# A change to a kernel

A Trainium2 kernel in raw Bass. Each change is traced through the code before it is run; then its result is given, and at the end why.

## The inputs

From the reference program:

~~~python
kernel_name = 'mk_gnn_preln_d2_gnn_r32_62fa8a'
~~~

The reference program's inputs, by name, type and shape:

~~~text
x: float32 [1250, 128]
src: int32 [20000]
dst: int32 [20000]
edge_attr_4: float32 [20000, 4]
L0_gnn_W: float32 [128, 128]
L0_gnn_b_W: float32 [128]
L0_gnn_a_src: float32 [128]
L0_gnn_a_dst: float32 [128]
L0_gnn_a_b: float32 [1]
L0_gnn_res_W: float32 [128, 128]
L0_gnn_res_b: float32 [128]
L0_gnn_Wi: float32 [384, 128]
L0_gnn_Wh_g: float32 [384, 128]
L0_gnn_bi: float32 [384]
L0_gnn_bh: float32 [384]
L1_gnn_W_edge: float32 [4, 128, 128]
L1_gnn_b_edge: float32 [4, 128]
L1_gnn_W_ih: float32 [384, 128]
L1_gnn_W_hh: float32 [384, 128]
L1_gnn_b_ih: float32 [384]
L1_gnn_b_hh: float32 [384]
~~~

## The kernel

This version passes the check below. Parts that the changes do not touch are left out, as marked.

~~~python
# ... lines 1 to 5 stand in the diff
ALU = mybir.AluOpType
ACT = mybir.ActivationFunctionType
AX = mybir.AxisListType
F32 = mybir.dt.float32
F16 = mybir.dt.float16
BF16 = mybir.dt.bfloat16
F8 = mybir.dt.float8e4
I32 = mybir.dt.int32
U16 = mybir.dt.uint16
P = 128
# ... lines 16 to 19 left out
NT = -(-N // P)
NP = NT * P
LAST = N - (NT - 1) * P
ET = -(-E // P)
EFULL = E // P
# ... lines 25 to 30 stand in the diff
SUB = WIN // 2
NW = NP // WIN
NS = NP // SUB
ETP = -(-ET // GROUP) * GROUP
assert ETP % LANE_PART == 0 and ETP % SLOW == 0
SLOTS = NW * ETP
KIND_0 = 31
CELLS = NT * WIN
HALF = CELLS // 2
# ... lines 40 to 45 left out
CHUNKS = ((0, 256), (256, 256), (512, 192), (704, 192), (896, 192), (1088, N - 1088))
NC1 = len(CHUNKS)
NG = NC1 // 2
RARE = 4
NSLOT = 26
SLOT_0 = ET - NSLOT
RARE_SPANS = ((0, 16), (13, NSLOT))
# ... lines 53 to 67 left out
B_W, A_SRC, A_DST, B_RES, B_GI, B_GH, B_IH, B_HH, B_EDGE, NB = 0, 1, 2, 3, 4, 7, 10, 13, 16, 20
def build(nc, x, src, dst, attr, W, b_W, a_src, a_dst, a_b, res_W, res_b, Wi, Wh_g, bi, bh,
          W_edge, b_edge, W_ih, W_hh, b_ih, b_hh, out):
    with ExitStack() as ctx:
        def sb(name, shape, dt):
            return ctx.enter_context(nc.sbuf_tensor(name, shape, dt))
# ... lines 74 to 77 left out
        def sems(tag, names):
            return namedtuple("Semaphores", names)(*(sem(tag + n) for n in names.split()))
        ident = sb("ident", [P, P], F32)
        diff = sb("diff", [P, P], F32)
        ones = sb("ones", [P, P], F32)
        iota = sb("iota", [P, CELLS], F16)
# ... lines 84 to 88 left out
        zero16 = sb("zero16", [P, HALF], BF16)
        power = sb("power", [P, NT], F32)
        few = sb("few", [P, 1], F32)
        ident16 = sb("ident16", [P, P], F16)
        a_rows = sb("a_rows", [P, P], F32)
        far = sb("far", [P, 1], F32)
        store = sb("store", [P, ETP * P], BF16)
        used = [0]
        def carve(shape, dt, size):
            lo, n = used[0], size * int(np.prod(shape))
            used[0] += n
            assert used[0] <= 2 * ETP * P
            v = store[:, lo // 2:(lo + n) // 2]
# ... lines 102 to 107 left out
        tmp_i = carve([4, 2, P], I32, 4)
        src_r = carve([2, P], I32, 4)
        dst_r = carve([2, P], I32, 4)
# ... lines 111 to 115 left out
        lane_hot = carve([P, ETP], BF16, 2)
        used[0] = 0
        m16 = [carve([NT, TYPES, 2, P], F16, 2) for q in range(2)]
        win_lo = sb("win_lo", [P, 2], F32)
        win_hi = sb("win_hi", [P, 2], F32)
        below = sb("below", [P, 2, NS], F32)
# ... lines 122 to 133 stand in the diff
        packed = digit_words[:, 0]
        full = digit_words[:].rearrange("p a n -> p (a n)")[:, 0:4 * TYPES * P].bitcast(F32).rearrange(
            "p (u n) -> p u n", u=2)
        tallies = sb("tallies", [P, 5 * NT * P], BF16)
        count = tallies[:, 0:2 * NT * P].bitcast(F32)
        excess = tallies[:, 2 * NT * P:3 * NT * P]
# ... lines 140 to 153 left out
        absent, s_rows, exp_a, exp_b = (scores[:, q] for q in range(4))
# ... lines 155 to 161 left out
        lane_no = exp_b[:, 0:P * LANE_PART // 2].bitcast(F16).rearrange("p (l k) -> p l k", l=P)
# ... lines 163 to 185 left out
        attn = sb("attn", [P, NT, P], F32)
# ... lines 187 to 208 left out
        by_type = spare[:, at:at + 2 * (TYPES + 1) * ETP].bitcast(F32)
        total = sb("total", [P, 2], F32)
# ... lines 211 to 215 left out
        slot_f = w_gat[:, 0:2 * NSLOT].rearrange("p (a u) -> p a u", a=2)
        slot_row = w_gat[:, 2 * NSLOT:3 * NSLOT].bitcast(I32)
        slot_dst = w_gat[:, 3 * NSLOT:3 * NSLOT + NHOT]
        slot_i = [b[:, q * NSLOT:(q + 1) * NSLOT].bitcast(I32) for b, n in ((diff, 4), (b_cols, 3)) for q in range(n)]
        slot_hot = tallies[:, 0:NHOT * RARE_W].bitcast(F16).rearrange("p (u d) -> p u d", u=NHOT)
# ... lines 221 to 227 stand in the diff
        big = ps("big", [P, 4, 512])
        small = ps("small", [P, 4, 512])
        psA, psB, psC, psD = (small[:, q] for q in range(4))
# ... lines 231 to 242 stand in the diff
        X = sems("x_", "ps sum stats mv var rstd norm hn hT_ps hT")
        F = sems("f_", "ps out")
        M = sems("m_", "rows index hots even odd near far")
        V = sems("v_", "total total_ps verdict general")
        Z = sems("z_", "plain flat lift bent start weights cells slot pair window counts sums kept biased zero nodes nodes_sb taken")
        table_rows = [nc.dram_tensor(f"messages_{q}", (TYPES * NP, 2 * P), F16) for q in range(2)]
        block = ctx.enter_context(nc.Block())
        def fwin(f):
            return f.rearrange("p (i d) -> p i d", i=NT)
        def there(n):
# ... lines 253 to 267 stand in the diff
            return (n * 2 + half) * ETP + k * SLOW + u
        def cell_banks(layer, k):
            pair = k % 2 if layer == 1 else (0, 0, 1, 0, 1)[k]
            return ((big[:, 2], big[:, 3]), (psB, psC))[pair]
# ... lines 272 to 278 left out
        def gather_bank(s, c):
            lo = start(1, c) - start(1, c // 2 * 2)
            return (psD, psA)[(NG * s + c // 2) % 2][:, lo:lo + width(1, c)]
        def nodes_bank(c):
            return big[:, c, 0:CH] if c < 2 else psA[:, 0:CH]
        @block.sync
        def _(sp):
            rest = EFULL - P
            sp.wait_ge(C.pads, 4)
# ... lines 288 to 302 left out
            def message_rows(s):
                for i in range(NT):
                    sp.wait_ge(T.lo, NT * s + i + 1)
# ... lines 306 to 324 left out
        def _(pool):
            g = nc.gpsimd
            g.memset(dst_r, PAD_DST).then_inc(C.pads, 1)
            g.memset(src_r[:, 1], 0).then_inc(C.pads, 1)
            g.memset(attr_r[:, 1], 0.0).then_inc(C.pads, 1)
            g.memset(xn[:, NT - 1], 0.0).then_inc(C.pads, 1)
            kw = dict(allow_small_or_imprecise_dtypes=True)
            g.iota(diff[:], pattern=[[1, P]], base=0, channel_multiplier=-1, **kw).then_inc(C.iota, 1)
            g.iota(iota_w[:], pattern=[[1, NS]], base=0, channel_multiplier=0, **kw).then_inc(C.iota, 1)
            g.iota(base_w[:], pattern=[[CELLS, NW]], base=0, channel_multiplier=0, **kw).then_inc(C.iota, 1)
            g.iota(row_up[:], pattern=[[P, 2]], base=1, channel_multiplier=1, **kw).then_inc(C.iota, 1)
            g.iota(row_down[:], pattern=[[-P, 2]], base=2 * P, channel_multiplier=-1, **kw).then_inc(C.iota, 1)
            g.iota(iota[:], pattern=[[1, CELLS]], base=0, channel_multiplier=0, **kw).then_inc(C.iota, 1)
            g.memset(zero16[:], 0.0).then_inc(C.const, 1)
            g.memset(power[:], -0.5).then_inc(C.const, 1)
# ... lines 340 to 345 stand in the diff
            pool.wait_ge(C.const, 5)
            norm_scale()
            pool.wait_ge(S0.bias_sb, 1)
            pool.wait_ge(E1.sq, 1)
# ... lines 350 to 353 left out
            g.tensor_tensor(edge_sq[:], edge_sq[:], edge_b[:], ALU.add).then_inc(E1.link, 1)
            pool.wait_ge(E1.link, 2)
            g.tensor_tensor(edge_q[:, 0:2], edge_sq[:, 0:2], edge_sq[:, 2:4], ALU.add).then_inc(E1.link, 1)
            pool.wait_ge(E1.link, 3)
            g.tensor_tensor(edge_q[:, 2:3], edge_q[:, 0:1], edge_q[:, 1:2], ALU.add).then_inc(E1.link, 1)
            pool.wait_ge(E1.link, 4)
            g.tensor_scalar(edge_q[:, 2:3], edge_q[:, 2:3], 1e-30, None, ALU.add).then_inc(E1.link, 1)
# ... lines 361 to 363 left out
            g.tensor_tensor(edge_b[:], be, edge_up[:, 0:1].to_broadcast([P, TYPES]), ALU.mult).then_inc(E1.bias, 1)
# ... lines 365 to 368 left out
            def slow_cells(n, J):
                pool.wait_ge(Z.window, 2 * n + 1)
# ... lines 371 to 401 left out
        def _(act):
            a = nc.scalar
            a.dma_start(wn[:, W_GAT], W).then_inc(L.w0, 16)
            a.dma_start(brow[B_W:B_W + 1], b_W.rearrange("(a d) -> a d", a=1)).then_inc(L.bias, 16)
            a.dma_start(brow[A_SRC:A_SRC + 1], a_src.rearrange("(a d) -> a d", a=1)).then_inc(L.bias, 16)
            a.dma_start(brow[A_DST:A_DST + 1], a_dst.rearrange("(a d) -> a d", a=1)).then_inc(L.bias, 16)
            a.dma_start(brow[B_RES:B_RES + 1], res_b.rearrange("(a d) -> a d", a=1)).then_inc(L.bias, 16)
            for v, at in ((bi, B_GI), (bh, B_GH), (b_ih, B_IH), (b_hh, B_HH)):
                a.dma_start(brow[at:at + 3], v.rearrange("(a d) -> a d", d=P)).then_inc(L.bias, 16)
            a.dma_start(ab_col[:], a_b.rearrange("(a b) -> a b", a=1).to_broadcast([P, 1])).then_inc(L.ab, 16)
            a.dma_start(wn[:, W_RES], res_W).then_inc(L.w1, 16)
            a.dma_start(brow[B_EDGE:B_EDGE + TYPES], b_edge).then_inc(L.bias, 16)
            for v, at, s in ((Wi, W_GI, L.w2), (Wh_g, W_GH, L.w3)):
                a.dma_start(wn[:, at:at + 3], v.rearrange("(g o) d -> o g d", o=P)).then_inc(s, 16)
            act.wait_ge(C.iota, 6)
            a.copy(lane_no, iota[:, 0:P].unsqueeze(2).to_broadcast([P, P, LANE_PART])).then_inc(C.lane_no, 1)
            act.wait_ge(S0.lanes_T, 1)
            a.copy(lanes16[:], big[:, 3, 0:ETP]).then_inc(S0.lanes16, 1)
            a.copy(fields[:, 0], big[:, 3, 0:ETP])
            act.wait_ge(S0.fields_T, 1)
            a.copy(fields[:, 2], psD[:, 0:ETP]).then_inc(S0.fields, 1)
            a.copy(fields[:, 1], psC[:, 0:ETP]).then_inc(S0.fields, 1)
            def layernorm_relu(tiles):
                for i in tiles:
                    last = a.activation(hn[:, i], xn[:, i], ACT.Relu, bias=nmr[:, i:i + 1],
# ... lines 427 to 441 stand in the diff
                    act.wait_ge(K.probs, n)
                a.activation(count[:], smallf[:, 0:NP], ACT.Copy, accum_out=total).then_inc(K.counted, 1)
            def excesses(n):
                act.wait_ge(K.counted, n + 1)
                if n > 0:
                    act.wait_ge(K.excess, n)
                a.activation(excess[:], count[:], ACT.Relu, bias=few[:, 0:1],
                             accum_out=excess_sum[:, n:n + 1]).then_inc(K.excess, 1)
            def slow_absences(J):
                act.wait_ge(K.countT, NT + J + 1)
                act.wait_ge(K.exps, J)
                a.activation(absent[:], smallf[:, 0:NP], ACT.Relu, bias=far[:, 0:1], scale=-FAR).then_inc(K.absent, 1)
            def slow_exponentials(J):
                act.wait_ge(Z.bent, J + 1)
                act.wait_ge(K.shift, J + 1)
                act.wait_ge(K.probT, NT + J)
                a.activation(exp_a[:], bent[:], ACT.Exp, bias=shift_col[:, 0:1]).then_inc(K.exps, 1)
# ... lines 459 to 463 left out
            def attn_out(n, J):
                act.wait_ge(K.recip, n + 1)
                a.activation(attn[:, bass.ds(J, 1)].rearrange("p a d -> p (a d)"), psD[:, 0:P], ACT.Copy,
                             scale=denom_r[:, 0:1]).then_inc(K.attn, 1)
# ... lines 468 to 483 stand in the diff
            act.wait_ge(S0.w_T, 1)
            a.copy(w_gat[:, 0:P], psA[:, 0:P])
            a.copy(wT[:, W_RES], psA[:, P:2 * P]).then_inc(S0.w_sb, 1)
            a.copy(bcol[:], psA[:, 2 * P:2 * P + NB]).then_inc(S0.bias_sb, 1)
            act.wait_ge(C.const, 5)
            act.wait_ge(S0.bias_sb, 1)
            a.activation(b_cols[:], ones[:], ACT.Copy, scale=bcol[:, B_W:B_W + 1]).then_inc(S0.b_cols, 1)
            act.wait_ge(C.ident, 1)
            a.activation(b_diag[:], ident[:], ACT.Copy, scale=bcol[:, B_W:B_W + 1]).then_inc(S0.b_diag, 1)
# ... lines 493 to 498 left out
            a.activation(dst_bias[:], proj[:, 3:4], ACT.Identity, bias=ab_col[:, 0:1])
            a.activation(a_rows[:], ones[:], ACT.Copy, scale=proj[:, 0:1]).then_inc(S0.folded, 1)
            for k in range(3):
                act.wait_ge(S0.w_T, 2 + k)
                a.copy(wT[:, 2 + 4 * k:6 + 4 * k], big[:, k].rearrange("p (m o) -> p m o", o=P)).then_inc(S0.w_sb, 1)
            act.wait_ge(S0.norm, 1)
# ... lines 505 to 510 stand in the diff
            a.copy(Wh[:, 0:9, 0:P].rearrange("p (b i) o -> p b i o", b=3), tiles3[:, :, :, 0:P])
            a.copy(Wh[:, 9, 0:P], psD[:, 0:P]).then_inc(S0.Wh, 1)
            a.activation(s_dst[:, 0:9].rearrange("p (b i) -> p b i", b=3), tiles3[:, :, :, P], ACT.Identity,
                         bias=dst_bias[:, 0:1])
            a.activation(s_dst[:, 9:10], psD[:, P:P + 1], ACT.Identity, bias=dst_bias[:, 0:1])
            a.activation(s_src[:, 0:9].rearrange("p (b i) -> p b i", b=3), tiles3[:, :, :, P + 1], ACT.Identity,
                         bias=proj[:, 2:3])
            a.activation(s_src[:, 9:10], psD[:, P + 1:P + 2], ACT.Identity, bias=proj[:, 2:3]).then_inc(S0.s_dst, 1)
# ... lines 519 to 524 left out
            a.activation(s_rows[:], smallf[:, 0:NP], ACT.Identity, bias=proj[:, 2:3]).then_inc(S0.s_rows, 1)
            turn(1)
            act.wait_ge(S0.s_fall, 1)
            a.activation(rise[:], s_rows[:], ACT.Exp, bias=s_back[:, 0:1], scale=RISE)
# ... lines 529 to 535 left out
            a.activation(wn[:, W_EDGE:NWT], wn[:, W_EDGE:NWT], ACT.Copy, scale=edge_up[:, 0:1]).then_inc(E1.wide, 1)
            act.wait_ge(E1.bias, 1)
# ... lines 538 to 547 left out
            def attention_in(g, c):
# ... lines 549 to 551 left out
                a.activation(aS[:, g % 2], big[:, c % 2, 0:CH], ACT.Identity,
                             bias=bcol[:, B_RES:B_RES + 1]).then_inc(G.aS, 1)
# ... lines 554 to 577 left out
            def second_h(y, c):
                act.wait_ge(X.hT_ps, y + 1)
                a.copy(h1[:, c * CH:(c + 1) * CH], big[:, c % 2, 0:CH]).then_inc(X.hT, 1)
# ... lines 581 to 628 left out
            def slow_counts(n):
                act.wait_ge(Z.window, 2 * n + 3)
# ... lines 631 to 643 left out
            def slow_step(s, parity):
                with act.Fori(0, NT) as J:
                    with act.Fori(0, TYPES) as t:
# ... lines 647 to 650 left out
                        a.copy(o[:, bass.ds(t * NP + J * P, P)], psB[:, 0:P]).then_inc(Z.kept, 1)
# ... lines 652 to 659 left out
            with act.If(flag):
# ... lines 661 to 666 left out
                a.activation(s_flat[:], s_rows[:], ACT.Copy, scale=SLOPE).then_inc(Z.flat, 1)
# ... lines 668 to 687 left out
        def _(dve):
            v = nc.vector
            n = [0]
            def link(ins):
                n[0] += 1
                ins.then_inc(S0.chain, 1)
                dve.wait_ge(S0.chain, n[0])
            dve.wait_ge(C.iota, 6)
            v.tensor_scalar(ident[:], diff[:], 0.0, None, ALU.is_equal).then_inc(C.ident, 1)
            v.tensor_scalar(ident16[:], diff[:], 0.0, UNIT, ALU.is_equal, ALU.mult).then_inc(C.ident16, 1)
            v.memset(far[:], FAR).then_inc(C.free, 1)
# ... lines 699 to 718 left out
            v.tensor_reduce(best80[:], psA[0:2 * NS, 0:2 * P], AX.X, ALU.max).then_inc(S0.best, 1)
# ... lines 720 to 726 left out
            link(v.tensor_scalar(fields_r[:, 1], notb[:, 0], float(BASE - 1), 1.0, ALU.mult, ALU.add))
            link(v.scalar_tensor_tensor(fields_r[:, 1], notb[:, 1], float(BASE ** 2 - BASE), fields_r[:, 1],
                                        ALU.mult, ALU.add))
            v.scalar_tensor_tensor(fields_r[:, 1], notb[:, 2], float(BASE ** 3 - BASE ** 2), fields_r[:, 1],
                                   ALU.mult, ALU.add).then_inc(S0.rows, 1)
# ... lines 732 to 737 left out
            last.then_inc(S0.stats, 1)
            def edge_scales():
                dve.wait_ge(E1.bound, 1)
                up, down = edge_up[:].bitcast(I32), edge_down[:, 0:1].bitcast(I32)
# ... lines 742 to 772 stand in the diff
            dve.wait_ge(C.lane_no, 1)
            for k in range(0, ETP, LANE_PART):
                last = v.tensor_tensor(lane_hot[:, :, k:k + LANE_PART],
                                       lanes16[:, k:k + LANE_PART].unsqueeze(1).to_broadcast([P, P, LANE_PART]),
                                       lane_no[:], ALU.is_equal)
            last.then_inc(S0.lanes, 1)
            def gate_biases():
                dve.wait_ge(S0.bias_sb, 1)
                for l, (gi, gh) in enumerate(((B_GI, B_GH), (B_IH, B_HH))):
                    link(v.tensor_tensor(gb[:, l, 0:2], bcol[:, gi:gi + 2], bcol[:, gh:gh + 2], ALU.add))
# ... lines 783 to 804 stand in the diff
                v.tensor_scalar(nibbles[:, 0, :, n * P:(n + 1) * P], pk, LOW_NIBBLES, None, ALU.bitwise_and)
                v.tensor_scalar(nibbles[:, 1, :, n * P:(n + 1) * P], pk, 4, LOW_NIBBLES,
                                ALU.logical_shift_right, ALU.bitwise_and).then_inc(K.digits, 1)
            def weigh(n):
                dve.wait_ge(K.counted, n + 1)
                if n == 0:
                    dve.wait_ge(S0.s_gain, 1)
                if n >= 2:
                    dve.wait_ge(K.probT, n - 1)
                v.scalar_tensor_tensor((exp_a, exp_b)[n % 2], rise[:], floors[:, n:n + 1], count[:], ALU.max,
                                       ALU.mult).then_inc(K.probs, 1)
            def slow_row_max(J):
                dve.wait_ge(K.absent, J + 1)
                dve.sem_inc(Z.taken, 1)
                v.tensor_tensor_reduce(masked[:], s_rows[:], absent[:], 1.0, LOWEST, ALU.subtract, ALU.max,
                                       top_col[:, 0:1]).then_inc(K.rowmax, 1)
                dve.wait_ge(K.rowmax, J + 1)
                sd = s_dst[:, bass.ds(J, 1)]
                v.scalar_tensor_tensor(bent[:], masked[:], s_lift[:, bass.ds(J, 1)], s_flat[:], ALU.add,
                                       ALU.max).then_inc(Z.bent, 1)
                v.scalar_tensor_tensor(logit_col[:], top_col[:], s_low[:, 0:1], sd, ALU.max, ALU.add).then_inc(K.logit, 1)
                dve.wait_ge(K.logit, J + 1)
# ... lines 827 to 830 left out
                v.scalar_tensor_tensor(shift_col[:], sd, SLOPE, lmax_col[:], ALU.mult,
                                       ALU.subtract).then_inc(K.shift, 1)
            def slow_weigh(J):
                dve.wait_ge(K.exps, J + 1)
                dve.wait_ge(K.counted, NT + J + 1)
                v.scalar_tensor_tensor(exp_a[:], exp_a[:], CEIL, count[:], ALU.min, ALU.mult).then_inc(K.probs, 1)
            def reciprocals(n):
                dve.wait_ge(K.agg, n + 1)
                v.tensor_scalar(denom[:], psD[:, P:P + 1], 1e-30, None, ALU.max).then_inc(K.denom, 1)
                dve.wait_ge(K.denom, n + 1)
# ... lines 841 to 866 stand in the diff
                    gate_biases()
                    dve.wait_ge(S0.s_rows, 1)
                    v.tensor_reduce(s_peak[:], s_rows[:], AX.X, ALU.max).then_inc(S0.s_peak, 1)
                    dve.wait_ge(S0.s_peak, 1)
                    v.tensor_scalar(s_back[:], s_peak[:], -RISE, None, ALU.mult)
                    v.tensor_scalar(floors[:], s_dst[:], s_peak[:, 0:1], -RISE, ALU.add, ALU.mult)
                    link(v.tensor_scalar(s_up[:], s_src[:], s_peak[:, 0:1], SLOPE, ALU.subtract, ALU.mult))
# ... lines 874 to 878 left out
            def totals():
                dve.wait_ge(K.counted, NT)
                dve.wait_ge(K.excess, NT)
                v.tensor_scalar(verdict[:, 2:3], rare_up[:, 0, 0:1], float(SLOT_0 + RARE_SPANS[0][1]), None, ALU.is_gt)
                for q, (lo, _) in enumerate(RARE_SPANS):
                    v.tensor_scalar(verdict[:, 3 + q:4 + q], rare_up[:, 1, q:q + 1], 2.0 * P - (SLOT_0 + lo), None,
                                    ALU.is_gt)
                v.tensor_reduce(total[:, 0:1], count_sum[:], AX.X, ALU.add)
                link(v.tensor_reduce(total[:, 1:2], excess_sum[:], AX.X, ALU.add))
                v.scalar_tensor_tensor(total[:, 1:2], s_top[:], -SLOPE * SPREAD, total[:, 1:2], ALU.is_lt,
                                       ALU.add).then_inc(V.total, 1)
# ... lines 890 to 895 left out
            def cell_front(layer, g, q, k, w, first=False):
# ... lines 897 to 904 left out
                v.scalar_tensor_tensor(vv[:, q, 0:w], cell_banks(layer, k)[1][:, 0:w], gb[:, layer, 2:3], uu[:, 0:w],
                                       ALU.add, ALU.add).then_inc(G.vv, 1)
            def cell_back(layer, lo, g, q, w):
# ... lines 908 to 910 left out
                v.tensor_tensor(dd[:, 0:w], h[:, cs], nn[:, q, 0:w], ALU.subtract).then_inc(G.dd, 1)
# ... lines 912 to 916 left out
                v.scalar_tensor_tensor(h1[:, cs], ee[:, 0:w], 0.5, nn[:, q, 0:w], ALU.mult,
                                       ALU.add).then_inc(G.h, 1)
# ... lines 919 to 922 left out
            def layer_sum(y, c):
                i = slice(2 * c, 2 * c + 2)
                dve.wait_ge(X.ps, y + 1)
                v.tensor_tensor(x1[:, i], xn[:, i], nodes_bank(c).rearrange("p (i d) -> p i d", d=P),
                                ALU.add).then_inc(X.sum, 1)
# ... lines 928 to 931 left out
            def variances(y, c):
# ... lines 933 to 938 left out
                v.tensor_scalar(var_e[:, i], mv[:, i, 1], EPS, None, ALU.add).then_inc(X.var, 1)
# ... lines 940 to 943 left out
            def features_in(s, i):
                n = NT * s + i
                dve.wait_ge(T.ps, n + 1)
                if n >= 2:
                    dve.wait_ge(T.lo, n - 1)
                v.tensor_tensor(full[:, i % 2], big[:, i % 2], edge_rows[:], ALU.add).then_inc(T.full, 1)
            def split_lo(s, i):
                dve.wait_ge(T.hi, NT * s + i + 1)
                v.tensor_tensor(m16[s % 2][:, i, :, 1], full[:, i % 2].rearrange("p (t o) -> p t o", t=TYPES),
                                m16[s % 2][:, i, :, 0], ALU.subtract).then_inc(T.lo, 1)
            def rare_slots():
                dve.wait_ge(S0.s_rows, 1)
                cell, sixths, fifths, window, lane, tile, kind = slot_i
# ... lines 957 to 972 left out
                v.scalar_tensor_tensor(slot_row, slot_f[:, 0], float(TYPES), kind, ALU.mult, ALU.add).then_inc(M.index, 1)
            def rare_hots(q):
                lo, end = RARE_SPANS[q]
# ... lines 976 to 1033 left out
            def slow_hots(n, kind):
                dve.wait_ge(Z.cells, n + 1)
                dve.sem_inc(Z.taken, 1)
                for half in range(2):
                    with dve.Fori(0, ETP // SLOW) as k:
                        for u in range(SLOW):
                            dve.wait_ge(Z.slot, slow_edges(n, half, k, u) + 1)
# ... lines 1041 to 1043 left out
                            v.tensor_scalar(lane_slot[:, u], iota[:, 0:P],
                                            fields[:, 0, bass.ds(SLOW * k + u, 1)], None,
                                            ALU.is_equal).then_inc(Z.pair, 1)
            def outputs(c):
                dve.wait_ge(F.ps, c + 1)
                v.tensor_tensor(xn[:, 2 * c:2 * c + 2], x1[:, 2 * c:2 * c + 2],
                                big[:, c % 2, 0:CH].rearrange("p (i d) -> p i d", d=P), ALU.add).then_inc(F.out, 1)
# ... lines 1051 to 1110 left out
            def slow_messages_in(c, g, q):
                dve.wait_ge(G.a_ps, g + 1)
                dve.wait_ge(G.gates, g - 1)
                v.scalar_tensor_tensor(aS[:, q], psA[:, 0:CH], edge_down[:, 1:2], biasT[:, c * CH:(c + 1) * CH],
                                       ALU.mult, ALU.add).then_inc(G.aS, 1)
            def slow_step(s, parity):
# ... lines 1117 to 1119 left out
                dve.sem_inc(Z.taken, 1)
                with dve.Fori(0, NT) as J:
                    with dve.Fori(0, TYPES) as t:
# ... lines 1123 to 1126 left out
                        v.scalar_tensor_tensor(biasT[:, bass.ts(J, P)], psB[:, P:2 * P],
                                               bcol[:, bass.ds(B_EDGE + t, 1)], biasT[:, bass.ts(J, P)],
                                               ALU.mult, ALU.add).then_inc(Z.biased, 1)
# ... lines 1130 to 1137 left out
            with dve.If(flag):
# ... lines 1139 to 1143 left out
                v.memset(by_type[:, TYPES * ETP:], 1.0).then_inc(Z.weights, 1)
# ... lines 1145 to 1170 left out
        def _(pe):
            t_ = nc.tensor
            mm = t_.matmul
            pe.wait_ge(C.ident, 1)
# ... lines 1175 to 1184 left out
            t_.transpose(psB[0:1, 0:2 * NS], best80[:], ident[0:2 * NS, 0:2 * NS]).then_inc(S0.best_T, 1)
# ... lines 1186 to 1194 left out
            pe.wait_ge(L.bias, 16 * 9)
# ... lines 1196 to 1199 left out
            t_.transpose(psA[:, 2 * P:2 * P + NB], brow[:], ident[0:NB, 0:NB]).then_inc(S0.w_T, 1)
# ... lines 1201 to 1208 left out
            mm(psA[:, 0:2], wn[:, W_GAT], bcol[:, A_SRC:A_DST + 1], start=True, stop=True, skip_group_check=True)
            mm(psA[:, 2:4], b_cols[:], bcol[:, A_SRC:A_DST + 1], start=True, stop=True,
               skip_group_check=True).then_inc(S0.proj_ps, 1)
            pe.wait_ge(S0.table, 1)
            pe.wait_ge(S0.fields, 2)
            pe.wait_ge(S0.proj, 1)
            pe.wait_ge(S0.hn, 1)
            for i in range(NT):
                last = t_.transpose(smallf[:, i * P:(i + 1) * P], hn[:, i], ident[:])
# ... lines 1218 to 1221 left out
            for i in range(NT):
                o = small[:, i // 3, i % 3 * (P + 2):(i % 3 + 1) * (P + 2)]
                mm(o, hT[:, i * P:(i + 1) * P], w_gat[:], start=True, stop=False, skip_group_check=True)
                last = mm(o[:, 0:P], ones[:], b_diag[:], start=False, stop=True, skip_group_check=True)
            last.then_inc(S0.Wh_ps, 1)
            def score_rows():
                pe.wait_ge(S0.Wh, 1)
                pe.wait_ge(S0.s_dst, 1)
# ... lines 1230 to 1257 stand in the diff
                    pe.wait_ge(K.probsb, n - 1)
                else:
                    pe.wait_ge(S0.s_rows, 1)
                for i in range(NT):
                    for q in range(TYPES):
                        last = mm(smallf[:, i * P:(i + 1) * P], A8[:, q // 2, i, n * P:(n + 1) * P, q % 2], ident16[:],
                                  start=(q == 0), stop=(q == TYPES - 1), skip_group_check=True)
                last.then_inc(K.countT, 1)
            def prob_turn(n, counted):
                pe.wait_ge(K.probs, n + 1)
                if not isinstance(n, int):
                    pe.wait_ge(K.absent, counted - NT)
                pe.wait_ge(K.counted, counted)
                e = exp_b if isinstance(n, int) and n % 2 else exp_a
                for i in range(NT):
                    last = t_.transpose(smallf[:, i * P:(i + 1) * P], e[:, i * P:(i + 1) * P], ident[:])
                last.then_inc(K.probT, 1)
            def aggregate(n):
                pe.wait_ge(K.probsb, n + 1)
                if later(n):
                    pe.wait_ge(K.attn, n)
                for i in range(NT):
                    last = mm(psD[:, 0:P + 1], probT[:, i * P:(i + 1) * P], Wh[:, i], start=(i == 0),
                              stop=(i == NT - 1), skip_group_check=True)
                last.then_inc(K.agg, 1)
            def edge_weights():
                pe.wait_ge(E1.wide, 1)
                for t in range(TYPES):
                    last = t_.transpose(psD[:, t * P:(t + 1) * P], wn[:, W_EDGE + t], ident[:])
                last.then_inc(E1.w_T, 1)
            def edge_biases():
# ... lines 1289 to 1301 stand in the diff
                    count_turn(J - 1)
# ... lines 1303 to 1315 stand in the diff
                    edge_weights()
                if J == 2:
                    edge_biases()
                    pe.wait_ge(E1.rows, 1)
                    pe.wait_ge(S0.gained, 1)
            def gates_h(layer, g, c, k):
# ... lines 1322 to 1324 left out
                mm(bank_n[:, CH:CH + w], wT[:, wh + 2], h, start=True, stop=True, skip_group_check=True)
                mm(bank_rz[:, 0:w], wT[:, wh], h, start=True, stop=False, skip_group_check=True)
                mm(bank_rz[:, CH:CH + w], wT[:, wh + 1], h, start=False, stop=False, skip_group_check=True)
            def gates_x(layer, g, c, k, q):
# ... lines 1329 to 1332 left out
                mm(bank_rz[:, 0:w], wT[:, wx], a, start=False, stop=True, skip_group_check=True)
                mm(bank_n[:, 0:w], wT[:, wx + 2], a, start=True, stop=True, skip_group_check=True)
                mm(bank_rz[:, CH:CH + w], wT[:, wx + 1], a, start=False, stop=True,
                   skip_group_check=True).then_inc(G.gates, 1)
# ... lines 1337 to 1339 left out
            def residual(c, attended):
                pe.wait_ge(K.attn, attended)
                mm(big[:, c % 2, 0:CH], wT[:, W_RES], hT[:, c * CH:(c + 1) * CH], start=True, stop=False,
                   skip_group_check=True)
                for i in range(2):
                    last = mm(big[:, c % 2, i * P:(i + 1) * P], attn[:, 2 * c + i], ident[:], start=False, stop=(i == 1),
                              skip_group_check=True)
# ... lines 1347 to 1370 left out
            def gather(s, p, tiles):
                lo, w = start(1, 2 * p), width(1, 2 * p) + width(1, 2 * p + 1)
# ... lines 1373 to 1375 left out
                for i in tiles:
                    pe.wait_ge(T.lo, NT * s + i + 1)
# ... lines 1378 to 1387 left out
            def rare_gather(s, q):
                if q == 0:
                    bank_free(s, RARE // 2)
                lo, end = RARE_SPANS[q]
# ... lines 1392 to 1396 left out
                for u in range(lo, end):
                    for part in range(2):
                        last = mm(gather_bank(s, RARE + q), rows16[:, u, part],
                                  slot_hot[:, HOTS_AT[q] + u, 0:width(1, RARE + q)],
                                  start=(u == lo and part == 0), stop=(u == end - 1 and part == 1),
                                  skip_group_check=True)
                last.then_inc(G.a_ps, 1)
            def dense_rare(s):
                bank_free(s, RARE // 2)
                for i in range(NT):
                    pe.wait_ge(T.lo, NT * s + i + 1)
                    for part in range(2):
                        for t in range(TYPES):
                            lo, w = CHUNKS[RARE]
# ... lines 1411 to 1416 left out
            pe.wait_ge(K.evac, NW)
# ... lines 1418 to 1446 left out
            pe.wait_ge(V.total, 1)
            mm(psA[:, 0:2], ones[:], total[:], start=True, stop=True,
               skip_group_check=True).then_inc(V.total_ps, 1)
# ... lines 1450 to 1479 left out
            pe.sem_inc(G.turn, 1)
            def slow_window(n):
                for half in range(2):
                    pe.wait_ge(Z.counts, n + 1)
                    for b in range(2):
                        mm(big[:, 2 * half + b, 0:HALF], zero16[:, 0:P], zero16[:], start=True, stop=False,
                           skip_group_check=True)
                    with pe.Fori(0, ETP // SLOW) as k:
                        for u in range(SLOW):
                            pe.wait_ge(Z.pair, slow_edges(n, half, k, u) + 1)
# ... lines 1490 to 1493 left out
                            last.then_inc(Z.slot, 1)
# ... lines 1495 to 1497 left out
                    last.then_inc(Z.window, 1)
            def slow_count_turn(n, J):
# ... lines 1500 to 1503 left out
                last.then_inc(K.countT, 1)
# ... lines 1505 to 1557 left out
            def slow_step(s, parity):
# ... lines 1559 to 1587 left out
                pe.sem_inc(G.turn, 1)
# ... lines 1589 to 1603 left out
            with pe.If(flag):
                pe.wait_ge(T.lo, NT)
                mm(psA[:, 0:2], zero16[:, 0:P], zero16[:, 0:2], start=True, stop=True,
                   skip_group_check=True).then_inc(Z.start, 1)
# ... lines 1608 to 1641 left out
def kernel(**inputs):
# ... lines 1643 to 1647 left out
    for name in INPUTS:
        a = np.ascontiguousarray(inputs[name])
        arrays["in_" + name] = a
        args.append(nc.dram_tensor("in_" + name, a.shape, mybir.dt.from_np(a.dtype), kind="ExternalInput").ap())
    o = nc.dram_tensor("out_0", (N, P), F32, kind="ExternalOutput").ap()
    build(nc, *args, o)
    return run(nc, [arrays], core_ids=[0]).results[0]["out_0"]
~~~

## The check

Each version is built for the chip and then run in the instruction-level simulator with its race detector on. The run must end, and the outputs must be finite and agree with the reference within bounds. A version can fail by a data race, a semaphore race, a deadlock, NaN or inf, wrong values, a read of memory that it has not written, or a refusal by the build. The simulator fills memory that was never written with NaN and refuses most reads of bytes that still belong to an earlier tile. The race detector takes semaphore waits and drains, with what follows from them, as order. Queue order serves between TensorE's matmuls and transposes, except in the row-tile case below; on another engine it does not order a compute instruction's write after an earlier compute instruction's read, whatever the distance. It also counts as data races, when nothing orders them, two engines on one PSUM bank and 32-partition quadrant, reads included; two matmuls from different row tiles of one tiling mode into one bank and quadrant; and two Pool instructions in which different Q7 cores both read or both write the same 16 partitions, the cores being counted from each operand's start partition. A wait on an engine's compute instruction covers its earlier compute instructions. Most reads of SBUF or PSUM bytes last written under another tensor's name are refused, padding included.

## Change 1, to the kernel above

~~~diff
--- before.py
+++ after.py
@@ -1,5 +1,6 @@
 from contextlib import ExitStack
 from collections import namedtuple
+from itertools import accumulate, groupby
 import numpy as np
 import concourse.bass as bass
 from concourse import mybir
@@ -25,6 +26,10 @@
 EREST = E - EFULL * P
 GROUP = 4
 RING = 2 * GROUP
+TILES = (27, 13, 10, 9, 8, 7, 7, 7, 6, 6, 6, 6) + 8 * (5,) + 2 * (5, 4) + 15 * (4,) + (1,)
+HOTS_BEFORE = (0, *accumulate(TILES))
+AHEAD = 63
+CELL_SETS = 4
 SLOW = 5
 LANE_PART = 20
 WIN = 64
@@ -122,12 +127,13 @@
         above = sb("above", [P, 2, NS], F32)
         ranks = sb("ranks", [P, 2, 2, NS], F32)
         best80 = sb("best80", [2 * NS, 1], F32)
-        rg_i = sb("rg_i", [1, 2, NW], I32)
-        rg_f = sb("rg_f", [1, 2, NW, 2], F32)
-        rg_n = sb("rg_n", [1, 3, NW], F32)
-        table = sb("table", [1, NW], I32)
+        limits = sb("limits", [1, NS], F32)
+        begin = sb("begin", [1, 2, NT, 4], F32)
+        ahead = sb("ahead", [1, NT, 4], F32)
+        words = sb("words", [1, 2, NT], I32)
+        table = sb("table", [1, NT], I32)
         fields = sb("fields", [P, 3, ETP], F32)
-        cell_w = sb("cell_w", [P, 2, ETP], F32)
+        cell_w = sb("cell_w", [P, CELL_SETS, ETP], F32)
         cell_hot = sb("cell_hot", [P, 6, CELLS], BF16)
         half_hot = cell_hot[:].rearrange("p u c -> p (u c)")[:, 0:RING * HALF].rearrange("p (u c) -> p u c", u=RING)
         digit_words = sb("digit_words", [P, 2, NT * P], U16)
@@ -221,7 +227,7 @@
         general = sb("general", [1, 1], I32)
         wn = sb("wn", [P, NWT, P], F32)
         wT = sb("wT", [P, NWT, P], F32)
-        brow = sb("brow", [NB, P], F32)
+        brow = attn[0:NB, NT - 1]
         bcol = sb("bcol", [P, NB], F32)
         gb = sb("gb", [P, 2, 4], F32)
         x1 = wn[:, 0:NT]
@@ -231,12 +237,12 @@
         smallf = small[:].rearrange("p b c -> p (b c)")
         bigf = big[:].rearrange("p b c -> p (b c)")
         L = sems("ld_", "attr src dst x w0 w1 w2 w3 w4 w5 w6 bias ab out")
-        C = sems("c_", "iota pads const ident ident16 free lane_no")
+        C = sems("c_", "limits iota pads const ident ident16 free lane_no")
         S0 = sems("s0_", "chain lane_rows lanes_T lanes16 rows ranks ranks_T best best_T table fields_T fields b_diag "
                   "w_T w_sb bias_sb hn stats var rstd norm lanes "
                   "h_T h_sb b_cols proj_ps proj folded Wh_ps Wh s_ps s_rows s_dst s_peak s_up s_fall s_gain gained")
         E1 = sems("e_", "sq link bound scale bias wide w_T w_sb spread rows_ps rows")
-        K = sems("k_", "cellw taken pair slot window evac digits countT absent counted excess rowmax logit "
+        K = sems("k_", "cellw pair slot evac digits countT absent counted excess rowmax logit "
                  "lmax shift exps probs probT probsb agg denom recip attn")
         G = sems("g_", "a_ps aS gates rz z uu vv n dd ee h turn")
         T = sems("t_", "ps full hi lo")
@@ -253,15 +259,21 @@
             return not isinstance(n, int) or 0 <= n < NT
         def later(n, k=1):
             return not isinstance(n, int) or n >= k
-        def edge_tiles(eng, j, ahead):
-            word = eng.value_load(table[0:1, j:j + 1], min_val=0, max_val=65536 * (ETP + 1))
-            first, second, tiles = eng.snap(word & 255), eng.snap((word >> 8) & 255), eng.snap(word >> 16)
-            total = eng.alloc_register()
-            eng.reg_mov(total, ahead + 2 * tiles)
-            return (first, second, tiles, ahead), eng.snap(total, min_val=0, max_val=4 * NS * ETP)
-        def sub_tile(first, k):
-            return nc.s_assert_within(first + k, 0, ETP - GROUP, skip_runtime_bounds_check_because=
-                                      "first is a tile of edges, and the groups from it on end within ETP")
+        def tile_ranges(eng, J):
+            word = eng.value_load(table[0:1, J:J + 1], min_val=0, max_val=(1 << 26) - 1)
+            first = eng.snap(word & 255)
+            starts = [first]
+            for shift in (8, 14, 20):
+                starts.append(eng.snap(first + ((word >> shift) & AHEAD)))
+            return (starts[0:2], starts[2:4])
+        def window_hots(j, starts):
+            for b, first in enumerate(starts):
+                before = HOTS_BEFORE[2 * j + b]
+                for lo in range(0, TILES[2 * j + b], 2):
+                    tiles = [nc.s_assert_within(first + u, 0, ETP - 1, skip_runtime_bounds_check_because=
+                                                "a start plus its tiles ends within ETP")
+                             for u in range(lo, min(lo + 2, TILES[2 * j + b]))]
+                    yield b, before + lo, tiles
         def slow_tile(s, J, t):
             return NT + (s * NT + J) * TYPES + t
         def slow_edges(n, half, k, u):
@@ -340,6 +352,9 @@
             g.memset(few[:], 1.0 - BASE).then_inc(C.const, 1)
             g.memset(ones[:], 1.0).then_inc(C.const, 1)
             g.memset(Wh[:, :, P:P + 1], 1.0).then_inc(C.const, 1)
+            for n, run in groupby(range(NS), lambda w: TILES[w]):
+                run = list(run)
+                g.memset(limits[:, run[0]:run[-1] + 1], float(ETP - n)).then_inc(C.limits, len(run))
             def norm_scale():
                 pool.wait_ge(S0.var, 1)
                 g.tensor_tensor(rstd[:], var_e[:], power[:], ALU.pow).then_inc(S0.rstd, 1)
@@ -427,15 +442,16 @@
                                         scale=rstd[:, i:i + 1])
                 return last
             def evac(J, half):
-                act.wait_ge(K.window, 2 * J + half + 1)
+                act.wait_ge(K.slot, HOTS_BEFORE[2 * (2 * J + half + 1)])
                 if J > 0:
                     act.wait_ge(K.digits, J)
                 o = packed.rearrange("p (i d) -> p i d", i=NT)[:, :, half * WIN:(half + 1) * WIN]
                 a.copy(o.rearrange("p i (b d) -> p b i d", b=2),
                        big[:, 2 * half:2 * half + 2, 0:HALF].rearrange("p b (i d) -> p b i d", d=SUB)
                        ).then_inc(K.evac, 1)
-            def window_cells(j, half):
-                a.activation(cell_w[:, half], fields[:, 2], ACT.Copy, bias=-float(CELLS * j)).then_inc(K.cellw, 1)
+            def window_cells(j):
+                a.activation(cell_w[:, j % CELL_SETS], fields[:, 2], ACT.Copy,
+                             bias=-float(CELLS * j)).then_inc(K.cellw, 1)
             def counts_out(n, total=None):
                 act.wait_ge(K.countT, n + 1)
                 if later(n):
@@ -468,16 +484,16 @@
             def turn(J):
                 if there(J - 1):
                     evac(J - 1, 1)
-                    if there(J):
-                        window_cells(2 * J + 1, 1)
+                    if 2 * J + 3 < NW:
+                        window_cells(2 * J + 3)
                 if there(J - 3):
                     probs_out(J - 3)
                 if there(J - 4):
                     attn_out(J - 4, J - 4)
                 if there(J):
                     evac(J, 0)
-                if there(J + 1):
-                    window_cells(2 * J + 2, 0)
+                if 2 * J + 4 < NW:
+                    window_cells(2 * J + 4)
                 if there(J - 1):
                     counts_out(J - 1, count_sum[:, J - 1:J])
                     excesses(J - 1)
@@ -505,6 +521,9 @@
             layernorm_relu(range(NT)).then_inc(S0.hn, 1)
             act.wait_ge(S0.h_T, 1)
             a.copy(hT[:], smallf[:, 0:NP]).then_inc(S0.h_sb, 1)
+            act.wait_ge(S0.fields, 1)
+            for j in range(CELL_SETS):
+                window_cells(j)
             act.wait_ge(S0.Wh_ps, 1)
             act.wait_ge(S0.folded, 1)
             tiles3 = small[:, 0:3, 0:3 * (P + 2)].rearrange("p b (i o) -> p b i o", o=P + 2)
@@ -742,31 +761,26 @@
                 link(v.tensor_scalar(edge_up[:], edge_q[:, 3:4], ROOM, None, ALU.mult))
                 link(v.tensor_scalar(up, up, 23, 23, ALU.logical_shift_right, ALU.logical_shift_left))
                 v.tensor_scalar(down, up, -1.0, float(263 << 23), ALU.mult, ALU.add).then_inc(E1.scale, 1)
-            def window_cells(j, half):
-                v.tensor_scalar(cell_w[:, half], fields[:, 2], -float(CELLS * j), None, ALU.add).then_inc(K.cellw, 1)
             dve.wait_ge(S0.stats, 1)
             v.tensor_scalar(var_e[:], mv[:, :, 1], EPS, None, ALU.add).then_inc(S0.var, 1)
             dve.wait_ge(S0.best_T, 1)
             dve.wait_ge(C.const, 5)
-            up, down = (psB[0:1, q * NS:(q + 1) * NS].rearrange("p (w b) -> p w b", b=2) for q in range(2))
-            begin, tiles_of, room = rg_f[:, 0], rg_n[:, 0], rg_n[:, 1]
+            dve.wait_ge(C.limits, NS)
+            up, down = (psB[0:1, q * NS:(q + 1) * NS] for q in range(2))
+            flat_begin = begin[:].rearrange("p q a b -> p q (a b)")
             part = CHUNKS[RARE][0] // SUB
             v.tensor_reduce(rare_up[:], psB[0:1, 0:2 * NS].rearrange("p (q w) -> p q w", q=2)[:, :, part:]
                             .rearrange("p q (a w) -> p q a w", a=2), AX.X, ALU.max)
-            link(v.tensor_scalar(rg_f[:, 1], down, -1.0, 2.0 * P, ALU.mult, ALU.add))
-            link(v.tensor_tensor(begin, rg_f[:, 1], up, ALU.min))
-            link(v.tensor_tensor(rg_f[:, 1], up, begin, ALU.subtract))
-            link(v.tensor_tensor(rg_n[:, 2], rg_f[:, 1, :, 0], rg_f[:, 1, :, 1], ALU.max))
-            link(v.tensor_scalar(rg_i[:, 0], rg_n[:, 2], GROUP - 1.0, None, ALU.add))
-            link(v.tensor_scalar(rg_i[:, 1], rg_i[:, 0], 2, None, ALU.logical_shift_right))
-            link(v.tensor_scalar(tiles_of, rg_i[:, 1], 1.0, float(GROUP), ALU.max, ALU.mult))
-            link(v.tensor_scalar(room, tiles_of, -1.0, float(ETP), ALU.mult, ALU.add))
-            link(v.tensor_tensor(begin, begin, room.unsqueeze(2).to_broadcast([1, NW, 2]), ALU.min))
-            link(v.scalar_tensor_tensor(rg_n[:, 2], begin[:, :, 1], 256.0, begin[:, :, 0], ALU.mult, ALU.add))
-            v.scalar_tensor_tensor(table[:], tiles_of, 65536.0, rg_n[:, 2], ALU.mult, ALU.add).then_inc(S0.table, 1)
-            dve.wait_ge(S0.fields, 2)
-            window_cells(0, 0)
-            window_cells(1, 1)
+            link(v.tensor_scalar(flat_begin[:, 0], down, -1.0, 2.0 * P, ALU.mult, ALU.add))
+            link(v.tensor_tensor(flat_begin[:, 0], flat_begin[:, 0], up, ALU.min))
+            link(v.tensor_tensor(flat_begin[:, 1], flat_begin[:, 0], limits[:], ALU.min))
+            link(v.tensor_tensor(ahead[:], begin[:, 1], begin[:, 1, :, 0:1].to_broadcast([1, NT, 4]), ALU.subtract))
+            link(v.tensor_scalar(ahead[:], ahead[:], 0.0, float(AHEAD), ALU.max, ALU.min))
+            v.scalar_tensor_tensor(words[:, 0], ahead[:, :, 1], 256.0, begin[:, 1, :, 0], ALU.mult, ALU.add)
+            link(v.scalar_tensor_tensor(ahead[:, :, 0], ahead[:, :, 3], float(AHEAD + 1), ahead[:, :, 2],
+                                        ALU.mult, ALU.add))
+            link(v.tensor_scalar(words[:, 1], ahead[:, :, 0], float(1 << 14), None, ALU.mult))
+            v.tensor_tensor(table[:], words[:, 0], words[:, 1], ALU.bitwise_or).then_inc(S0.table, 1)
             dve.wait_ge(S0.rstd, 1)
             v.scalar_tensor_tensor(nmr[:], mv[:, :, 0], -1.0, rstd[:], ALU.mult, ALU.mult).then_inc(S0.norm, 1)
             dve.wait_ge(S0.lanes16, 1)
@@ -783,22 +797,17 @@
                     v.tensor_scalar(gb[:, l, 0:2], gb[:, l, 0:2], 0.5, None, ALU.mult)
                     v.tensor_copy(gb[:, l, 2:3], bcol[:, gi + 2:gi + 3])
                     link(v.tensor_scalar(gb[:, l, 3:4], bcol[:, gh + 2:gh + 3], 0.5, None, ALU.mult))
-            def one_hots(j, half, tiles_of):
-                first, second, tiles, ahead = tiles_of
+            def one_hots(j, starts):
                 dve.wait_ge(K.cellw, j + 1)
-                dve.sem_inc(K.taken, 1)
-                with dve.Fori(0, tiles, GROUP) as k:
-                    before = dve.snap(ahead + 2 * k)
-                    for b, begin in enumerate((first, second)):
-                        tile = sub_tile(begin, k)
-                        for u in range(0, GROUP, 2):
-                            dve.wait_ge(K.slot, before + b * GROUP + u + 2)
-                            for q in (u, u + 1):
-                                last = v.tensor_scalar(half_hot[:, b * GROUP + q], iota[:, b * HALF:(b + 1) * HALF],
-                                                       cell_w[:, half, bass.ds(tile + q, 1)],
-                                                       fields[:, 1, bass.ds(tile + q, 1)],
-                                                       ALU.is_equal, ALU.mult)
-                            last.then_inc(K.pair, 2)
+                for b, before, tiles in window_hots(j, starts):
+                    end = before + len(tiles)
+                    if end > RING:
+                        dve.wait_ge(K.slot, end - RING)
+                    for q, tile in enumerate(tiles):
+                        last = v.tensor_scalar(half_hot[:, (before + q) % RING], iota[:, b * HALF:(b + 1) * HALF],
+                                               cell_w[:, j % CELL_SETS, bass.ds(tile, 1)],
+                                               fields[:, 1, bass.ds(tile, 1)], ALU.is_equal, ALU.mult)
+                    last.then_inc(K.pair, len(tiles))
             def read_digits(n):
                 dve.wait_ge(K.evac, 2 * n + 2)
                 pk = packed.rearrange("p (i d) -> p i d", i=NT)
@@ -841,26 +850,21 @@
                 if later(n):
                     dve.wait_ge(K.attn, n)
                 v.reciprocal(denom_r[:], denom[:]).then_inc(K.recip, 1)
-            def next_range(j):
-                if j < NW:
-                    ranges[j], ends[j] = edge_tiles(dve, j, ends[j - 1])
             def turn(J):
                 if there(J):
-                    one_hots(2 * J, 0, ranges[2 * J])
+                    one_hots(2 * J, ranges[J][0])
                 if there(J - 1):
                     read_digits(J - 1)
                 if there(J):
-                    one_hots(2 * J + 1, 1, ranges[2 * J + 1])
+                    one_hots(2 * J + 1, ranges[J][1])
+                if there(J + 1):
+                    ranges[J + 1] = tile_ranges(dve, J + 1)
+                if there(J - 1):
+                    weigh(J - 1)
                 if there(J - 3):
                     reciprocals(J - 3)
-                if there(J - 1):
-                    weigh(J - 1)
-                next_range(2 * J + 2)
-                next_range(2 * J + 3)
             dve.wait_ge(S0.table, 1)
-            ranges, ends = {}, {-1: 0}
-            next_range(0)
-            next_range(1)
+            ranges = {0: tile_ranges(dve, 0)}
             for J in range(NT):
                 turn(J)
                 if J == 0:
@@ -1230,28 +1234,19 @@
                 for lo, hi in spans():
                     last = mm(smallf[:, lo:hi], a_rows[:], hT[:, lo:hi], start=True, stop=True)
                 last.then_inc(S0.s_ps, 1)
-            def window(j, half, tiles_of):
+            def window(j, half, starts):
                 if later(j, 2):
                     pe.wait_ge(K.evac, j - 1)
-                for b in range(2):
-                    mm(big[:, 2 * half + b, 0:2], zero16[:, 0:P], zero16[:, 0:2], start=True, stop=False,
-                       skip_group_check=True)
-                first, second, tiles, ahead = tiles_of
-                with pe.Fori(0, tiles, GROUP) as k:
-                    before = pe.snap(ahead + 2 * k)
-                    for b, begin in enumerate((first, second)):
-                        tile = sub_tile(begin, k)
-                        for u in range(0, GROUP, 2):
-                            pe.wait_ge(K.pair, before + b * GROUP + u + 2)
-                            for q in (u, u + 1):
-                                last = mm(big[:, 2 * half + b, 0:HALF],
-                                          lane_hot[:, :, bass.ds(tile + q, 1)].rearrange("p l a -> p (l a)"),
-                                          half_hot[:, b * GROUP + q], start=False, stop=False, skip_group_check=True)
-                            last.then_inc(K.slot, 2)
-                for b in range(2):
-                    last = mm(big[:, 2 * half + b, 0:2], zero16[:, 0:P], zero16[:, 0:2], start=False, stop=True,
-                              skip_group_check=True)
-                last.then_inc(K.window, 1)
+                for b, before, tiles in window_hots(j, starts):
+                    end = before + len(tiles)
+                    pe.wait_ge(K.pair, end)
+                    for q, tile in enumerate(tiles):
+                        u = before + q - HOTS_BEFORE[2 * j + b]
+                        last = mm(big[:, 2 * half + b, 0:HALF],
+                                  lane_hot[:, :, bass.ds(tile, 1)].rearrange("p l a -> p (l a)"),
+                                  half_hot[:, (before + q) % RING], start=(u == 0),
+                                  stop=(u == TILES[2 * j + b] - 1), skip_group_check=True)
+                    last.then_inc(K.slot, len(tiles))
             def count_turn(n):
                 pe.wait_ge(K.digits, n + 1)
                 if n >= 2:
@@ -1289,13 +1284,10 @@
                 pe.wait_ge(E1.w_sb, 1)
                 pe.wait_ge(E1.spread, 1)
                 mm(psD, ones[:], spread.rearrange("p t o -> p (t o)"), start=True, stop=True).then_inc(E1.rows_ps, 1)
-            ahead = [0]
-            def next_window(j, half):
-                tiles_of, ahead[0] = edge_tiles(pe, j, ahead[0])
-                window(j, half, tiles_of)
             def turn(J):
                 if there(J):
-                    next_window(2 * J, 0)
+                    lower, upper = tile_ranges(pe, J)
+                    window(2 * J, 0, lower)
                 if J == 0:
                     score_rows()
                 if there(J - 1):
@@ -1303,13 +1295,12 @@
                 if there(J - 3):
                     aggregate(J - 3)
                 if there(J):
-                    next_window(2 * J + 1, 1)
+                    window(2 * J + 1, 1, upper)
                 if there(J - 2):
                     prob_turn(J - 2, min(J, NT))
             pe.wait_ge(S0.lanes, 1)
             pe.wait_ge(C.ident16, 1)
             pe.wait_ge(S0.w_sb, 4)
-            pe.sem_inc(K.slot, RING)
             for J in range(NT):
                 turn(J)
                 if J == 1:
~~~

### Trace

1. Hunks in order.
 - Imports and constants: `TILES`, `HOTS_BEFORE`, `AHEAD`, `CELL_SETS`.
 - Buffers: `rg_*` give way to `limits`, `begin`, `ahead`, `words`; `table` shrinks to NT words; `cell_w` grows from 2 to 4 sets.
 - `brow` moves into `attn[0:NB, NT - 1]`.
 - Semaphores: `C.limits` added, `K.taken` and `K.window` removed.
 - `tile_ranges` and `window_hots` replace `edge_tiles` and `sub_tile`.
 - Pool: memsets of `limits`.
 - ScalarE: `evac` waits on `K.slot`; all `window_cells` run here.
 - VectorE: new table arithmetic, unrolled `one_hots`, `weigh` before `reciprocals`.
 - TensorE: unrolled `window` without zero matmuls; `pe.sem_inc(K.slot, RING)` removed.

2. Sizes. `Wh[:, 0:9]` plus `Wh[:, 9]` gives NT = 10, so NP = 1280, WIN = 64, SUB = 32, NW = 20, NS = 40, CELLS = 640, HALF = 320. `TILES` has 12 + 8 + 4 + 15 + 1 = 40 entries. Its sum is 112 + 40 + 18 + 60 + 1 = 231, so `HOTS_BEFORE` has 41 entries. The largest index, in `evac(9, 1)`, is 2·20 = 40. SBUF: the small row tensors drop from 800 to 760 bytes, `brow` frees 512, and `cell_w` adds 8·ETP. The growth is small.

3. `limits`: do the memsets sum to the awaited count? The runs are 1,1,1,1,1,3,4,9,1,1,16,1, which total 40 = NS, and `dve.wait_ge(C.limits, NS)` needs all of them. The writes are disjoint columns of partition 0, so one Q7 core does them all. They stand on Pool before any wait printed there, so no cycle arises.

4. Table arithmetic. `flat_begin[:, 0]` becomes min(256 − down, up), then the minimum with `limits`; each reader follows a `link`. Each instruction has at most one PSUM input. `ahead` is clamped to 0..63. `words[:, 0]` is at most 63·256 + 255 = 16383, below 2^14. `words[:, 1]` is at most 4095·16384, exact in fp32, being a 12-bit number times a power of two. The `bitwise_or` therefore joins disjoint fields, and the maximum is 2^26 − 1, as `max_val` says. The raw-bit mode of the Trainium skill's VectorE scalar-operand page makes the OR exact.

5. Does the write of `ahead[:, :, 0]` race with the preceding unlinked instruction, which reads `ahead[:, :, 1]`? The read takes elements 1, 5, 9, …; the write takes 0, 4, 8, …. No byte is shared. The inputs `ahead[:, :, 3]` and `[:, :, 2]` were linked. `words[:, 0]` was written without a link, but the two following links wait on later VectorE instructions, and such a wait covers earlier ones. Closed, on a byte-exact view.

6. Bounds. A start is `first` plus a clamped difference, hence at most max(first, begin of that sub-window). In each group of four the first entry has the most tiles: 27,13,10,9; 8,7,7,7; 6×4; 5×4 twice; 5,4,5,4; 4×4 three times; 4,4,4,1. So `first` ≤ ETP − TILES for all four, and start + u ≤ ETP − 1. A sub-window with up = 0 has begin 0, which the clamp lifts to `first`. In bounds for all data.

7. Can static tile counts lose edges? If the data exceeded `TILES` or 63, the counts would fall short. `counts_out` accumulates `count_sum`, `totals` sums it into `total`, and a verdict follows whose `flag` selects the slow blocks. The comparing lines are left out. Extra tiles cannot double count, because `iota[:, b * HALF:(b + 1) * HALF]` against `cell_w` admits only that sub-window's cells.

8. Ring. `one_hots(0)`: hots 0..7 need no wait; for hots 8 and 9, `end` = 10 and the wait is `K.slot` ≥ 2. Sub-window 0 ends with the single hot 26; sub-window 1 starts at 27, so the pair 27, 28 occupies slots 3 and 4 and waits for 21. Hots 19 and 20, the earlier users, are then consumed. The last hot, 230, waits for 223, and slot 6 last held hot 222. TensorE waits `K.pair` ≥ `end`, incremented by the second hot of the pair, whose wait covers the first. The same slot arithmetic stands on both sides.

9. The removed `sem_inc` also held back VectorE's first writes to `half_hot`. Is that needed? `one_hots(0)` waits `K.cellw` ≥ 1, from ScalarE after `act.wait_ge(S0.h_T, 1)`, hence after TensorE transposed `hn` and everything those waits imply. No early reader of `cell_hot` is printed; unprinted ones cannot be judged.

10. PSUM. `start=(u == 0)` covers the full 320 columns with M = 128, so the first product overwrites every column later read; the PSUM page's `first_mm` rule clears the bank's bits over all quadrants written. Later products add. TILES = 1 gives start and stop on one matmul. Windows j ≥ 2 wait `K.evac` ≥ j − 1, the evacuation of window j − 2 in the same banks. Windows 0 and 1 follow `S0.w_sb` ≥ 4.

11. `evac(0, 0)` waits for HOTS_BEFORE[2] = 40, reached only by window 0's last matmul; `evac(0, 1)` waits for HOTS_BEFORE[4] = 59. TensorE alone increments `K.slot`, and matmuls complete in order. Reads of banks 0 and 1 then meet writes only in banks 2 and 3.

12. `cell_w`. Four sets are written first; `fields[:, 2]` is covered by `S0.fields` ≥ 1, its own increment. Turn 0 writes 4, turn 1 writes 5 and 6, turn 2 writes 7 and 8, up to 19 at J = 8. The order is consecutive, so `K.cellw` ≥ j + 1 is right. Set 4%4 = 0 is rewritten after `evac(0, 0)`: window 0's hots were consumed, so VectorE had finished reading set 0. Set 5%4 = 1 follows `evac(0, 1)`. The same holds at 2J + 3 and 2J + 4. `fields[:, 1]` is copied earlier on ScalarE, so the removed `S0.fields` wait on VectorE is covered by `K.cellw`.

13. Deadlock from `weigh` before `reciprocals`? At turn J, `weigh(J-1)` needs `counts_out(J-1)`, after `attn_out(J-4)`, which needs `K.recip` ≥ J − 3, given by `reciprocals(J-4)` in VectorE turn J − 1. The counts need `count_turn(J-1)`, before `aggregate(J-3)` on TensorE, and `read_digits(J-1)`, before `weigh` on VectorE. At J = 5: `weigh(4)` needs `counted` 5 and `probT` 3; `prob_turn(2)` ran in TensorE turn 4. No cycle. Start-up: ScalarE's first cells need `S0.h_T`, hence `S0.table`, `S0.norm` and `S0.hn`, all issued before VectorE's turn 0.

14. `brow`. Nine DMAs write partitions 0–19 of `attn` tile 9; `pe.wait_ge(L.bias, 16 * 9)` precedes the transpose. `attn_out(9, 9)` comes after ScalarE waited `S0.w_T`, so both the read and the DMAs are over. The name is `attn` throughout, and `residual` reads after `K.attn`. Other early uses of `attn` would be in left-out lines.

15. Weighing. No printed line leads to a fault. The riskiest new access is the rewriting of `cell_w[:, j % CELL_SETS]` while VectorE may still read it; `act.wait_ge(K.slot, HOTS_BEFORE[2 * (2 * J + half + 1)])` closes it through TensorE's wait on `K.pair`. The remaining doubt lies in unprinted users of `cell_hot` and `attn`. The forecast is a pass.

Verdict before the run: it passes the check (chance of passing: 80 in 100).

### Result

The version failed with a data race.

~~~text
RaceCondition: Single-core race (core 0)
WRITE(store) without proper synchronization with prior op READ(store) which is PE instruction #6, but this WRITE is only synchronized with PE instructions through #5.
Prior Instruction I-7095 :  PE Matmult wait:S[s0_rows]>=1 out=[dt.float32@small_set+1536:[[2048, 128], [1, 128]]] in=[dt.float32@ident_set:[[128, 128], [1, 128]], dt.float32@store_set+4096:[[10240, 128], [1, 128]]] start_tensor_calc=True stop_tensor_calc=True is_transpose=True tile_size=(128, 128) tile_position=(0, 0) 
Current Instruction I-1719 : DVE TensorTensor wait:S[c_lane_no]>=1 out=[dt.bfloat16@store_set:[[20480, 128], [160, 128], [1, 20]]] in=[dt.float16@lanes16_set:[[160, 128], [0, 128], [1, 20]], dt.float16@scores_set+7680:[[10240, 128], [1, 2560]]] op=AluOpType.is_equal 
~~~

## Trying a fix

The message names a VectorE write of `store`: the first `lane_hot` product, waiting `c_lane_no`. The prior reader is a TensorE transpose, PE instruction #6, waiting `s0_rows`, reading `store` at 4096 and writing `small` at 1536, which is `psD`; VectorE is synchronized only through #5. `lane_hot` is carved from offset 0 after `used[0] = 0`, over earlier scratch. ScalarE copies `psD` and `psC` after `S0.fields_T` and increments `S0.fields` twice. Change 1 deleted `dve.wait_ge(S0.fields, 2)` with VectorE's `window_cells` calls; it also kept `lane_hot` behind these transposes. Step 12 replaced it by `K.cellw`, which VectorE awaits only in `one_hots`, after the overwrite. A repair must order the transposes before the loop; waiting there leaves the table work unhindered.

~~~diff
--- before.py
+++ after.py
@@ -785,4 +785,5 @@
             v.scalar_tensor_tensor(nmr[:], mv[:, :, 0], -1.0, rstd[:], ALU.mult, ALU.mult).then_inc(S0.norm, 1)
             dve.wait_ge(S0.lanes16, 1)
+            dve.wait_ge(S0.fields, 2)
             dve.wait_ge(C.lane_no, 1)
             for k in range(0, ETP, LANE_PART):
~~~

Both `S0.fields` increments follow `S0.fields_T`, so the wait should cover the transposes before `lane_hot` overwrites `store`, as it did before the change. No cycle appears: ScalarE's copies need `S0.rows`, which VectorE increments earlier, and they stand before `layernorm_relu`. The risk is a later fault hidden so far, in left-out users of `cell_hot` or `attn`, or from the removed `K.slot` start; the printed ring and evacuation counts agree. Chance of passing: 85 in 100.

The patched version passed the check.

The run confirms the patched version under the check; it was not run on a chip. The patch cures the fault. It also orders the `lane_hot` loop after ScalarE's field copies, as the deleted wait did; a VectorE wait on `S0.fields_T` there, which was not run, would order the transposes without those copies. The reset of `used[0]` ahead of `lane_hot` rests on left-out lines; the size of `lane_hot`, which fills `store`, and the message's write at the start of `store` fix the offset.

## Why change 1 failed

The rule that decides is the check's: only waits and drains, with what follows from them, order one engine's write after another's read. The Trainium skill's overview agrees that engines are ordered only by semaphores. Before the change, the deleted wait stood ahead of the whole loop, and both increments it counted came after the transposes. A chip could transpose overwritten fields and count wrongly; how often the timing would allow it is not run.

The trace in hindsight. Step 12 went wrong: "so the removed `S0.fields` wait on VectorE is covered by `K.cellw`". It asked only who reads `fields`. It did not ask what else the deleted wait held back, nor where the replacement stands.

The printed code pointed there. `lane_hot` is carved from `store` and by its size fills it; `src_r` and `dst_r` are carved from the same tensor. That the field transposes read `store` stands in left-out lines; the message shows it. ScalarE increments `S0.lanes16` before it waits `S0.fields_T`, so that semaphore could not stand in for the deleted wait.

Step 9 asked the right kind of question, but only about the removed `sem_inc` and `half_hot`. Step 15 then placed the doubt in `cell_hot` and `attn`, away from `store`; the patched version passed with both as the change left them. The sums in steps 2, 3, 6 and 8 recount correctly.

To carry over. When a change deletes a wait, for instance because the work that it fed moves to another engine, check every later access on the old engine that the wait also ordered, above all writes to a tensor carved over scratch that another engine still reads; a replacement wait placed after those accesses does not cover them.
